# A change to a kernel

A Trainium2 kernel in raw Bass. Each change is traced through the code before it is run; then its result is given, and at the end why.

## The inputs

From the reference program:

~~~python
kernel_name = 'mk_conv_preact_d4_conv_nchw1024_r4_d78267'
~~~

The reference program's inputs, by name, type and shape:

~~~text
x: float32 [8, 256, 32, 32]
L0_conv_in_proj_w: float32 [768, 256]
L0_conv_in_proj_b: float32 [768]
L0_conv_dw_w: float32 [256, 1, 3]
L0_conv_dw_b: float32 [256]
L0_conv_dbc_w: float32 [34, 256]
L0_conv_dbc_b: float32 [34]
L0_conv_A_log: float32 [2, 8]
L0_conv_Dparam: float32 [2]
L0_conv_mobius: float32 [2, 4]
L0_conv_out_proj_w: float32 [256, 256]
L0_conv_out_proj_b: float32 [256]
L1_conv_gate_w: float32 [8, 256]
L1_conv_w1: float32 [8, 256, 256]
L1_conv_w2: float32 [8, 256, 256]
L1_conv_w3: float32 [8, 256, 256]
L2_conv_ow1: float32 [512, 256, 3, 3]
L2_conv_ob1: float32 [512]
L2_conv_w1: float32 [64, 256, 1, 1]
L2_conv_g1: float32 [64]
L2_conv_b1: float32 [64]
L2_conv_m1: float32 [64]
L2_conv_v1: float32 [64]
L2_conv_ow2: float32 [128, 64, 3, 3]
L2_conv_ob2: float32 [128]
L2_conv_w2: float32 [64, 64, 3, 3]
L2_conv_g2: float32 [64]
L2_conv_b2: float32 [64]
L2_conv_m2: float32 [64]
L2_conv_v2: float32 [64]
L2_conv_ow3: float32 [128, 64, 3, 3]
L2_conv_ob3: float32 [128]
L2_conv_w3: float32 [256, 64, 1, 1]
L2_conv_g3: float32 [256]
L2_conv_b3: float32 [256]
L2_conv_m3: float32 [256]
L2_conv_v3: float32 [256]
L3_conv_weights: float32 [256, 64]
~~~

## The kernel

This version passes the check below. Parts that the changes do not touch are left out, as marked.

~~~python
from contextlib import ExitStack
import concourse.bass as bass
from concourse import mybir
F32 = mybir.dt.float32
BF16 = mybir.dt.bfloat16
F32R = mybir.dt.float32r
ALU = mybir.AluOpType
ACT = mybir.ActivationFunctionType
AX = mybir.AxisListType.X
P = 128
B = 8
C = 256
KC = C // P
SIDE = 32
N = SIDE * SIDE
NT = N // P
HALF = 512
NH = N // HALF
PAD = SIDE + 2
HEADS = 2
S = 8
# ... lines 22 to 34 left out
class Stage:
    def __init__(self, nc, ctx, tag):
        self.nc, self.ctx, self.tag, self.sems = nc, ctx, tag, {}
    def sb(self, name, shape, dt=F32):
        return self.ctx.enter_context(self.nc.sbuf_tensor(f"{self.tag}_{name}", shape, dt))
    def sem(self, name):
        if name not in self.sems:
            self.sems[name] = self.ctx.enter_context(self.nc.semaphore(f"{self.tag}_{name}"))
        return self.sems[name]
    def clear(self):
        for s in self.sems.values():
            self.nc.gpsimd.sem_clear(s)
# ... lines 47 to 49 left out
        self.eng, self.sem, self.n = eng, sem, 0
# ... lines 51 to 62 left out
def norm_spread(nc, dve, st, link, moments, psum, m=0):
    dve.wait_ge(st.sem("group_means"), m + 1)
    link(nc.vector.tensor_copy(moments[:, 0:KC, 3], psum[:, 0:KC]))
    link(nc.vector.tensor_tensor(moments[:, 0:KC, 4], moments[:, 0:KC, 0], moments[:, 0:KC, 3], ALU.subtract))
    link(nc.vector.tensor_tensor(moments[:, 0:KC, 4], moments[:, 0:KC, 4], moments[:, 0:KC, 4], ALU.mult))
    nc.vector.tensor_tensor(moments[:, 0:KC, 5], moments[:, 0:KC, 4], moments[:, 0:KC, 1],
                            ALU.add).then_inc(st.sem("spread_ready"), 1)
def norm_end(nc, dve, st, moments, psum, m=0):
    dve.wait_ge(st.sem("group_vars"), m + 1)
    nc.vector.tensor_scalar(moments[:, 0:KC, 6], psum[:, 8:8 + KC], GN_EPS, None,
                            ALU.add).then_inc(st.sem("var_eps"), 1)
    dve.wait_ge(st.sem("rstd"), m + 1)
def norm_stats_vector(nc, dve, st, link, x, stats, moments, psum, m=0):
# ... lines 76 to 78 left out
def norm_means_tensor(nc, pe, st, moments, average, psum, m=0):
    pe.wait_ge(st.sem("means_ready"), m + 1)
    nc.tensor.matmul(psum[:, 0:KC], average[:, :], moments[:, 0:KC, 2], start=True,
                     stop=True).then_inc(st.sem("group_means"), 1)
def norm_vars_tensor(nc, pe, st, moments, average, psum, m=0):
    pe.wait_ge(st.sem("spread_ready"), m + 1)
    nc.tensor.matmul(psum[:, 8:8 + KC], average[:, :], moments[:, 0:KC, 5], start=True,
                     stop=True).then_inc(st.sem("group_vars"), 1)
def norm_stats_tensor(nc, pe, st, moments, average, psum, m=0):
    norm_means_tensor(nc, pe, st, moments, average, psum, m)
    norm_vars_tensor(nc, pe, st, moments, average, psum, m)
def norm_stats_pool(nc, pool, st, moments, minus_half, m=0):
    pool.wait_ge(st.sem("var_eps"), m + 1)
    nc.gpsimd.tensor_tensor(moments[:, 0:KC, 7], moments[:, 0:KC, 6], minus_half[:, 0:KC],
# ... lines 93 to 100 left out
def image(ap, b):
    return ap[bass.ds(b, 1), :, :].rearrange("a (k p) n -> (a p) k n", p=P)
def build_scan_layer(nc, t, ps, xcur):
    with ExitStack() as ctx:
        st = Stage(nc, ctx, "l0")
        sem = st.sem
        sel = st.sb("sel", [3 * ROWS, ROWS, P], BF16)
        forward = st.sb("forward", [P, HEADS, NT, N], BF16)
        backward = st.sb("backward", [P, HEADS, NT, N], BF16)
        average = st.sb("average", [P, P])
        ident = st.sb("ident", [P, P])
        minus_half = st.sb("minus_half", [P, 4])
        in_w = st.sb("in_w", [P, KC, 3 * C])
        out_w = st.sb("out_w", [P, KC, C])
        dbc_w = st.sb("dbc_w", [P, KC, HEADS * DBC])
        in_b = st.sb("in_b", [P, 6])
        out_b = st.sb("out_b", [P, KC])
        dw_w = st.sb("dw_w", [P, KC, 3])
        dw_b = st.sb("dw_b", [P, KC])
        dbc_b = st.sb("dbc_b", [P, HEADS * DBC])
        decay = st.sb("decay", [P, HEADS, S])
        skip = st.sb("skip", [P, HEADS])
        with ExitStack() as own:
# ... lines 124 to 129 left out
            mob = so.sb("mob", [P, HEADS * 4])
            sc = so.sb("sc", [P, HEADS, 8])
# ... lines 132 to 144 left out
            rest = [
                (below[:, :], t["below"]), (average[:, :], t["average"]), (ident[:, :], t["ident"]),
# ... lines 147 to 151 left out
                (out_b[:, :], t["out_b"]),
# ... lines 153 to 155 left out
                (decay[:, :, :], t["L0_conv_A_log"].rearrange("h s -> (h s)").partition_broadcast(P).rearrange("p (h s) -> p h s", h=HEADS)),
                (skip[:, :], t["L0_conv_Dparam"].partition_broadcast(P)),
            ]
            with nc.Block() as block:
# ... lines 160 to 174 left out
                def _(pool):
                    nc.gpsimd.memset(minus_half[:, :], -0.5).then_inc(so.sem("const"), 1)
# ... lines 177 to 182 left out
                def _(dve):
                    link = Chain(dve, chain)
                    tt, ts, stt = nc.vector.tensor_tensor, nc.vector.tensor_scalar, nc.vector.scalar_tensor_tensor
                    dve.wait_ge(so.sem("const"), 3)
                    dve.wait_ge(loaded, 16 * n_loads)
                    m = mob[:, :].rearrange("p (h m) -> p h m", h=HEADS)
# ... lines 189 to 191 left out
                    link(stt(sc[:, :, 4], sc[:, :, 4], -1.0, sc[:, :, 4], ALU.mult, ALU.max))
# ... lines 193 to 197 left out
                    link(ts(sc[:, :, 3], sc[:, :, 3], 1e-6, None, ALU.add))
                    for h in range(HEADS):
                        a, b, c, d = (sc[:, h, j:j + 1] for j in range(4))
                        nr, ni, dr, di, u, v, den = (x[:, :] for x in w)
                        link(ts(nr, zx[:, :], a, b, ALU.mult, ALU.add))
                        link(ts(ni, zy[:, :], a, None, ALU.mult))
                        link(ts(dr, zx[:, :], c, d, ALU.mult, ALU.add))
# ... lines 205 to 207 left out
                        link(tt(den, den, u, ALU.add))
# ... lines 209 to 211 left out
                        link(tt(u, u, v, ALU.add))
# ... lines 213 to 217 left out
                        link(stt(score[:, :], v, 1.3, u, ALU.mult, ALU.add))
                        link(nc.vector.memset(counts[:, :, :], 0.0))
                        for c_ in range(NT):
                            mine = score[:, N + c_:N + c_ + 1]
                            lo, hi = c_ * P, (c_ + 1) * P
                            if c_:
                                link(ts(junk[:, 0:lo], score[:, 0:lo], mine, None, ALU.is_le, ALU.add,
                                        accum_out=counts[:, c_, 0:1]))
                            link(ts(junk[:, lo:N], score[:, lo:N], mine, None, ALU.is_lt, ALU.add,
                                    accum_out=counts[:, c_, 1:2]))
                            link(stt(junk[:, 0:P], score[:, lo:hi], mine, below[:, :], ALU.is_equal, ALU.mult))
                            link(nc.vector.tensor_reduce(counts[:, c_, 2:3], junk[:, 0:P], AX, ALU.add))
                        link(nc.vector.tensor_reduce(rank[:, :], counts[:, :, :], AX, ALU.add))
                        if h:
                            dve.wait_ge(so.sem("ranks_used"), h)
                        for c_ in range(NT):
                            link(ts(forward[:, h, c_, :], token[:, 0:N], rank[:, c_:c_ + 1], None, ALU.is_equal))
                            last = ts(diag[:, c_, :], ident[:, :], rank[:, c_:c_ + 1], None, ALU.mult)
# ... lines 236 to 243 left out
                def _(pe):
                    pe.wait_ge(so.sem("const"), 3)
                    for h in range(HEADS):
# ... lines 247 to 254 left out
        moments = st.sb("moments", [P, KC, 8])
        xf = st.sb("xf", [P, KC, N])
        dbc = st.sb("dbc", [P, NT, HEADS, DBC])
        sp_t = st.sb("sp_t", [P, 6, NT, HEADS])
        rows = st.sb("rows", [P, NT, HEADS, ROWS])
        rows_rest = st.sb("rows_rest", [P, NT, HEADS, ROWS])
        rows3 = st.sb("rows3", [P, NT, HEADS, 3, ROWS], BF16)
        turned = st.sb("turned", [P, N])
        ssm_xt3 = st.sb("ssm_xt3", [P, HEADS * 3 * N // 2])
        ssm = ssm_xt3[:, 0:KC * (N + 2)].rearrange("p (k n) -> p k n", k=KC)
        xt3 = ssm_xt3[:, :].bitcast(BF16).rearrange("p (h a n) -> p h a n", h=HEADS, a=3)
        res = st.sb("res", [P, 2, KC, N])
        gate = st.sb("gate", [P, 2, KC, N])
        rows_p = st.sb("rows_p", [3 * ROWS, 2, HEADS, N], BF16)
        xp = st.sb("xp", [P, 2, HEADS, N])
        dbx = st.sb("dbx", [P, 2, N])
# ... lines 271 to 277 stand in the diff
                 + [("project", 4, j) for j in range(NH)] + [("move_x", 0, 0), ("project", 5, 0), ("move_x", 0, 1),
                                                            ("project", 5, 1)]
                 + [("move_rows", h, j) for h in range(HEADS) for j in range(NH)]
                 + [("move_x", 1, j) for j in range(NH)])
        PREPARE_DVE = (2, 4, 5, 6, 7, 8, 9, 10)
        PREPARE_PE = [(n + 1) * 54 // 48 - n * 54 // 48 for n in range(3 * STEPS)]
        def bank(g):
# ... lines 285 to 293 left out
        def run(steps, count):
            for _ in range(count):
                next(steps, None)
        def scan_block(scan_b, prepare_b, norm_b, even):
            scan, prepare, norm = scan_b is not None, prepare_b is not None, norm_b is not None
            mine, other = (0, 1) if even else (1, 0)
            with nc.Block() as block:
                @block.sync
                def _(sp):
                    if norm:
                        if prepare:
# ... lines 305 to 321 stand in the diff
                            if s == 0:
                                ins = nc.gpsimd.tensor_copy(acc[:, h, :], seen[:, i % 2, :])
                            else:
                                pool.wait_ge(sem("summed"), i)
                                ins = nc.gpsimd.tensor_tensor(acc[:, h, :], acc[:, h, :], seen[:, i % 2, :], ALU.add)
                            ins.then_inc(sem("summed"), 1)
                    if norm:
                        norm_stats_pool(nc, pool, st, moments, minus_half)
                @block.scalar
                def _(act):
                    def project(m, j):
                        g = await_filled(act, "project", m, j)
                        part = (ssm[:, m, 1 + j * HALF:1 + (j + 1) * HALF] if m < 2 else
                                (res if m < 4 else gate)[:, other, m % 2, j * HALF:(j + 1) * HALF])
                        nc.scalar.activation(part, ps[:, bank(g):bank(g) + HALF], ACT.Silu,
                                             bias=in_b[:, m:m + 1]).then_inc(read(g), 1)
                        return g
                    def conv_silu(k):
                        act.wait_ge(sem("conv_ready"), k + 1)
                        nc.scalar.activation(xf[:, k, :], xf[:, k, :], ACT.Silu,
                                             bias=dw_b[:, k:k + 1]).then_inc(sem("xf_ready"), 1)
# ... lines 343 to 348 left out
                    def gate_silu(k):
                        for j in range(NH):
                            g = project(4 + k, j)
                            act.wait_ge(read(g), g // 2 + 1)
                            part = gate[:, other, k, j * HALF:(j + 1) * HALF]
                            nc.scalar.activation(part, part, ACT.Silu).then_inc(sem("gate_ready"), 1)
                    def moved_x(h, j):
                        g = await_filled(act, "move_x", h, j)
                        nc.scalar.activation(xp[:, other, h, j * HALF:(j + 1) * HALF], ps[:, bank(g):bank(g) + HALF],
                                             ACT.Copy).then_inc(read(g), 1)
                    if prepare:
# ... lines 360 to 377 left out
                        for j in range(NH):
# ... lines 379 to 381 left out
                            part = gate[:, other, 1, j * HALF:(j + 1) * HALF]
                            nc.scalar.activation(part, part, ACT.Silu).then_inc(sem("gate_ready"), 1)
                            if j == 0:
                                act.wait_ge(sem("dt_decay"), 1)
                                nc.scalar.activation(rows[:, :, :, 0:S], rows[:, :, :, 0:S],
                                                     ACT.Exp).then_inc(sem("decay_ready"), 1)
                        for h in range(HEADS):
                            for j in range(NH):
                                g = await_filled(act, "move_rows", h, j)
                                nc.scalar.activation(rows_p[:, other, h, j * HALF:(j + 1) * HALF],
                                                     ps[0:3 * ROWS, bank(g):bank(g) + HALF],
                                                     ACT.Copy).then_inc(read(g), 1)
# ... lines 394 to 404 stand in the diff
                    tt, ts, stt = nc.vector.tensor_tensor, nc.vector.tensor_scalar, nc.vector.scalar_tensor_tensor
                    def preparation():
                        dve.wait_ge(sem("border"), 2)
                        for k in range(KC):
                            for j in range(NH):
                                g = ORDER.index(("project", k, j))
                                dve.wait_ge(read(g), g // 2 + 1)
                            link(ts(xf[:, k, :], ssm[:, k, 0:N], dw_w[:, k, 0:1], None, ALU.mult))
                            link(stt(xf[:, k, :], ssm[:, k, 1:N + 1], dw_w[:, k, 1:2], xf[:, k, :], ALU.mult, ALU.add))
                            stt(xf[:, k, :], ssm[:, k, 2:N + 2], dw_w[:, k, 2:3], xf[:, k, :], ALU.mult,
                                ALU.add).then_inc(sem("conv_ready"), 1)
                            yield
                        for h in range(HEADS):
# ... lines 418 to 430 left out
                            tt(flat, ps[:, bank(g):bank(g) + NT * HEADS * DBC].rearrange("p (t r) -> p t r", t=NT),
                               dbc_b[:, :].unsqueeze(1).to_broadcast([P, NT, HEADS * DBC]), ALU.add).then_inc(read(g), 1)
                            dve.wait_ge(read(g), g // 2 + 1)
                            raw = dbc[:, :, :, 0]
                            stt(sp_t[:, 0, :, :], raw, -1.0, raw, ALU.mult, ALU.min).then_inc(sem("minus_abs"), 1)
                            yield
                        dve.wait_ge(sem("soft_exp"), 1)
                        ts(sp_t[:, 2, :, :], sp_t[:, 1, :, :], 1.0, None, ALU.add).then_inc(sem("one_plus"), 1)
                        yield
                        dve.wait_ge(sem("soft_ln"), 1)
                        link(ts(sp_t[:, 4, :, :], sp_t[:, 2, :, :], -1.0, None, ALU.add))
                        link(ts(sp_t[:, 5, :, :], sp_t[:, 4, :, :], 0.0, None, ALU.is_equal))
                        link(tt(sp_t[:, 4, :, :], sp_t[:, 4, :, :], sp_t[:, 5, :, :], ALU.add))
                        link(nc.vector.reciprocal(sp_t[:, 4, :, :], sp_t[:, 4, :, :]))
                        link(tt(sp_t[:, 3, :, :], sp_t[:, 3, :, :], sp_t[:, 5, :, :], ALU.add))
                        link(tt(sp_t[:, 3, :, :], sp_t[:, 3, :, :], sp_t[:, 1, :, :], ALU.mult))
                        link(tt(sp_t[:, 3, :, :], sp_t[:, 3, :, :], sp_t[:, 4, :, :], ALU.mult))
                        link(stt(sp_t[:, 0, :, :], raw, 0.0, sp_t[:, 3, :, :], ALU.max, ALU.add))
                        for h in range(HEADS):
                            dt = sp_t[:, 0, :, h].unsqueeze(2).to_broadcast([P, NT, S])
                            a = decay[:, h, :].unsqueeze(1).to_broadcast([P, NT, S])
                            link(tt(rows[:, :, h, 0:S], dt, a, ALU.mult))
                            link(tt(rows[:, :, h, S:2 * S], dt, dbc[:, :, h, 1:1 + S], ALU.mult))
                            link(nc.vector.tensor_copy(rows[:, :, h, 2 * S:3 * S], dbc[:, :, h, 1 + S:1 + 2 * S]))
                        nc.vector.memset(sp_t[:, 4, 0, 0:1], 0.0).then_inc(sem("dt_decay"), 1)
                        yield
                        dve.wait_ge(sem("decay_ready"), 1)
                        split_vector(nc, link, [rows3[:, :, :, i, :] for i in range(3)], rows[:, :, :, :],
                                     rows_rest[:, :, :, :]).then_inc(sem("rows3_ready"), 1)
                    def norm_of_next():
# ... lines 461 to 477 stand in the diff
                            dve.wait_ge(sem("db_used"), i + 1)
                            dve.wait_ge(sem("da_spread"), i + 1)
                            nc.vector.tensor_tensor_scan(states[:, i % 2, :], ps[:, 0:2 * HALF], dbx[:, i % 2, :], 0.0,
                                                         ALU.mult, ALU.add).then_inc(sem("da_used"), 1)
                            dve.wait_ge(sem("da_used"), i + 1)
                            dve.wait_ge(sem("c_spread"), i + 1)
                            if i >= 2:
                                dve.wait_ge(sem("summed"), i - 1)
                            tt(seen[:, i % 2, :], ps[:, 4 * HALF:6 * HALF], states[:, i % 2, :],
                               ALU.mult).then_inc(sem("seen_ready"), 1)
# ... lines 488 to 513 stand in the diff
                        g = ORDER.index(name)
                        if g >= 2:
                            pe.wait_ge(read(g), g // 2)
                        return g
                    def project(m, j):
                        g = group("project", m, j)
                        for k in range(KC):
                            ins = nc.tensor.matmul(ps[:, bank(g):bank(g) + HALF], in_w[:, k, m * P:(m + 1) * P],
# ... lines 522 to 525 left out
                    def turn(h, j):
                        pe.wait_ge(sem("xf_ready"), h + 1)
                        g = group("turn", h, j)
                        for c_ in range(NT // NH):
                            lo = (j * (NT // NH) + c_) * P
                            ins = nc.tensor.transpose(ps[:, bank(g) + c_ * P:bank(g) + (c_ + 1) * P],
                                                      xf[:, h, lo:lo + P], ident[:, :])
# ... lines 533 to 546 left out
                    def preparation():
# ... lines 548 to 556 left out
                        for c_ in range(NT):
                            for k in range(KC):
                                lo = bank(g) + c_ * HEADS * DBC
                                ins = nc.tensor.matmul(ps[:, lo:lo + HEADS * DBC], xf[:, k, c_ * P:(c_ + 1) * P],
# ... lines 561 to 573 left out
                        for h in range(HEADS):
# ... lines 575 to 587 left out
                    prep = preparation() if prepare else iter(())
                    if scan:
                        for i in range(STEPS):
                            h, s = divmod(i, S)
                            for n, (q, at, ready, used) in enumerate(((S + s, 2, "db_spread", "db_used"),
                                                                      (s, 0, "da_spread", "da_used"),
                                                                      (2 * S + s, 4, "c_spread", "seen_ready"))):
                                if i:
                                    pe.wait_ge(sem(used), i)
                                for j in range(NH):
                                    lo = (at + j) * HALF
                                    ins = nc.tensor.matmul(ps[:, lo:lo + HALF], sel[:, q, :],
                                                           rows_p[:, mine, h, j * HALF:(j + 1) * HALF],
                                                           start=True, stop=True)
# ... lines 602 to 615 stand in the diff
                    for h in range(HEADS):
                        for j in range(NH):
                            if scan:
                                pe.wait_ge(sem("yt3_ready"), h + 1)
                                lo = (4 + 2 * h + j) * HALF
                                for c_ in range(NT):
                                    for i in range(3):
# ... lines 623 to 644 stand in the diff
        with nc.Fori(0, B // 2 - 1) as pair:
            scan_block(pair * 2, pair * 2 + 1, pair * 2 + 2, True)
            scan_block(pair * 2 + 1, pair * 2 + 2, pair * 2 + 3, False)
        scan_block(B - 2, B - 1, None, True)
        scan_block(B - 1, None, None, False)
def split_pair(nc, link, high, low, full):
    link(nc.vector.tensor_copy(high, full))
    return nc.vector.tensor_tensor(low, full, high.bitcast(F32), ALU.subtract)
PRODUCTS = ((0, 0), (0, 1), (1, 0))
def build_expert_layer(nc, t, ps, src, dst):
    with ExitStack() as ctx:
        st = Stage(nc, ctx, "l1")
        sem = st.sem
# ... lines 658 to 660 left out
        average = st.sb("average", [P, P])
        ident = st.sb("ident", [P, P], BF16)
        minus_half = st.sb("minus_half", [P, 4])
        index = st.sb("index", [P, E])
        with ExitStack() as own:
            staged = own.enter_context(nc.sbuf_tensor("w_staged", [P, 2, KC, E, C], F32))
            loads = [
                (gate_w[:, :, :], t["gate_w"].rearrange("(k p) e -> p k e", p=P)),
                (sel[:, :, :], t["sel_experts"].bitcast(BF16)), (average[:, :], t["average"]),
                (ident[:, :], t["ident_bf16"].bitcast(BF16)), (index[:, :], t["index"].partition_broadcast(P)),
            ]
            weights = ((w1, "w1"), (w3, "w3"), (w2, "w2"))
            with nc.Block() as block:
# ... lines 674 to 691 left out
                def _(pool):
                    nc.gpsimd.memset(minus_half[:, :], -0.5).then_inc(sem("const"), 1)
# ... lines 694 to 699 left out
        moments = st.sb("moments", [P, KC, 8])
# ... lines 701 to 711 left out
        mixed = st.sb("mixed", [P, HALF])
# ... lines 713 to 725 left out
        with nc.Fori(0, B // EXPERT_IMGS) as turn:
            b0 = turn * EXPERT_IMGS
            with nc.Block() as block:
                @block.sync
                def _(sp):
                    for m in range(EXPERT_IMGS + 1):
                        if m < EXPERT_IMGS:
                            if m >= 2:
                                sp.wait_ge(sem(f"stored{m - 2}"), 16)
                            sp.dma_start(x[:, m % 2], image(src, b0 + m)).then_inc(sem(f"x_loaded{m}"), 16)
                        if m:
                            sp.wait_ge(sem("new_x"), NH * KC * m)
                            sp.dma_start(image(dst, b0 + m - 1), x[:, (m - 1) % 2]).then_inc(sem(f"stored{m - 1}"), 16)
                    for m in range(max(0, EXPERT_IMGS - 2), EXPERT_IMGS):
                        sp.wait_ge(sem(f"stored{m}"), 16)
                @block.gpsimd
                def _(pool):
                    for m in range(EXPERT_IMGS):
                        norm_stats_pool(nc, pool, st, moments, minus_half, m)
# ... lines 745 to 768 left out
                def _(dve):
                    link = Chain(dve, sem("dve_chain"))
                    tt, ts, stt = nc.vector.tensor_tensor, nc.vector.tensor_scalar, nc.vector.scalar_tensor_tensor
                    def spread(v):
                        return v.unsqueeze(2).to_broadcast([P, NT, E])
                    def choose(m):
                        dve.wait_ge(sem("exped"), m + 1)
                        link(nc.vector.tensor_reduce(best[:, :, 1], prob[:, :, :], AX, ALU.add))
# ... lines 777 to 781 left out
                        for r in range(2):
                            link(nc.vector.tensor_reduce(best[:, :, 2 + r], left[:, :, :], AX, ALU.max))
                            link(tt(work[:, :, :], left[:, :, :], spread(best[:, :, 2 + r]), ALU.not_equal))
                            link(stt(work[:, :, :], work[:, :, :], float(E), idx, ALU.mult, ALU.add))
                            link(nc.vector.tensor_reduce(best[:, :, 4], work[:, :, :], AX, ALU.min))
                            link(tt(first[:, :, :], idx, spread(best[:, :, 4]), ALU.is_equal))
                            link(stt(left[:, :, :], first[:, :, :], -2.0, left[:, :, :], ALU.mult, ALU.add))
                            link(tt(first[:, :, :], first[:, :, :], prob[:, :, :], ALU.mult))
                            link(tt(comb[:, :, :], comb[:, :, :], first[:, :, :], ALU.add))
                        link(tt(best[:, :, 5], best[:, :, 2], best[:, :, 3], ALU.add))
# ... lines 792 to 795 left out
                    def router(part, m):
# ... lines 797 to 799 left out
                        elif part == "spread":
                            norm_spread(nc, dve, st, link, moments, small, m)
                        elif part == "end":
                            norm_end(nc, dve, st, moments, small, m)
# ... lines 804 to 814 left out
                    def new_x(k):
                        m, j, _, _ = steps[k]
                        dve.wait_ge(sem("down_done"), k + 1)
                        for c in range(KC):
                            part = x[:, m % 2, c, j * HALF:(j + 1) * HALF]
                            nc.vector.tensor_tensor(part, bank(5 + c), part, ALU.add).then_inc(sem("new_x"), 1)
                    for i, (m, j, e, f) in enumerate(steps):
# ... lines 822 to 826 left out
                        tt(mixed[:, :], act1[:, i % 2, :], weight[:, (i // KC) % 2, :], ALU.mult).then_inc(sem("mixed_ready"), 1)
# ... lines 828 to 838 left out
                def _(pe):
# ... lines 840 to 881 left out
                    def down(i):
                        m, j, e, f = steps[i]
                        pe.wait_ge(sem("split_ready"), i + 1)
                        if e == 0 and f == 0 and i:
                            pe.wait_ge(sem("new_x"), KC * (i // (E * KC)))
# ... lines 887 to 901 left out
class Coordinates:
# ... lines 903 to 905 left out
    def vector(self, nc, link, i, off, bias, grid):
        stt, ts = nc.vector.scalar_tensor_tensor, nc.vector.tensor_scalar
# ... lines 908 to 912 left out
    def stored(self, q, i):
# ... lines 914 to 918 left out
def build_offsets_1(nc, t, ps, xcur, dense, coords):
    with ExitStack() as ctx:
        st = Stage(nc, ctx, "o1")
        sem = st.sem
# ... lines 923 to 925 left out
        average = st.sb("average", [P, P])
        minus_half = st.sb("minus_half", [P, 4])
        pad = st.sb("pad", [P, IMGS, 2, KC, PAD, PAD], F32R)
        with ExitStack() as own:
# ... lines 930 to 936 left out
            with nc.Block() as block:
# ... lines 938 to 947 left out
                def _(pool):
                    nc.gpsimd.memset(minus_half[:, :], -0.5).then_inc(sem("const"), 1)
# ... lines 950 to 954 left out
        moments = st.sb("moments", [P, KC, 8])
        co = Coordinates(st, P)
        kinds = [(m, k, y) for m in range(IMGS) for k in range(KC) for y in range(2)]
        with nc.Fori(0, B // IMGS) as turn:
            b0 = turn * IMGS
            with nc.Block() as block:
                @block.sync
                def _(sp):
                    for m in range(IMGS):
                        sp.dma_start(x[:, m], image(xcur, b0 + m)).then_inc(sem(f"x_loaded{m}"), 16)
                    for m in range(IMGS):
                        sp.wait_ge(sem("xn_ready"), KC * (m + 1))
                        sp.dma_start(dense[bass.ds((b0 + m) * C, C), :].rearrange("(k p) n -> p k n", p=P),
                                     x[:, m]).then_inc(sem("stored"), 16)
                    for i, (m, k, y) in enumerate(kinds):
                        sp.wait_ge(sem("coords_ready"), i + 1)
                        for q in range(P // BLK):
                            blk = (b0 + m) * (C // BLK) + k * (P // BLK) + q
                            sp.dma_start(coords[bass.ds(blk, 1), y, :, :, :].rearrange("a s p n -> (a p) s n"),
                                         co.stored(q, i)).then_inc(sem(f"coords_stored{i}"), 16)
                    for i in range(len(kinds)):
                        sp.wait_ge(sem(f"coords_stored{i}"), 16 * (P // BLK))
                    sp.wait_ge(sem("stored"), 16 * IMGS)
# ... lines 978 to 1021 left out
def build_gather(nc, t, ps, dense, coords, gathered, blocks, tag):
    with ExitStack() as ctx:
        st = Stage(nc, ctx, tag)
        sem = st.sem
# ... lines 1026 to 1034 left out
        res = st.sb("res", [P, 2, HALF])
# ... lines 1036 to 1054 left out
        with nc.Fori(0, blocks // (SETS * UNITS)) as turn:
            n0 = turn * (SETS * UNITS)
            with nc.Block() as block:
                @block.sync
                def _(sp):
# ... lines 1060 to 1067 left out
                    for r in range(SETS * NH):
                        s, j = divmod(r, NH)
                        sp.wait_ge(sem("res_ready"), r + 1)
                        sp.dma_start(gathered[bass.ds((n0 + s * UNITS) * BLK, P), j * HALF:(j + 1) * HALF],
                                     res[:, r % 2, :]).then_inc(sem(f"stored{r}"), 16)
                    for r in range(SETS * NH):
                        sp.wait_ge(sem(f"stored{r}"), 16)
                @block.scalar
                def _(act):
                    def evacuate(r):
                        act.wait_ge(sem("folded"), NG * (r + 1))
                        if r >= 2:
                            act.wait_ge(sem(f"stored{r - 2}"), 16)
                        nc.scalar.activation(res[:, r % 2, :], ps[:, (6 + r % 2) * HALF:(7 + r % 2) * HALF],
                                             ACT.Copy).then_inc(sem("res_ready"), 1)
                    for i in range(n):
# ... lines 1084 to 1087 left out
                        nc.scalar.activation(wts[:, i % WB, :, :].rearrange("p y n -> p (y n)"), ps[:, lo:lo + 2 * HALF],
                                             ACT.Abs, bias=index[:, 0:1]).then_inc(sem("distance_ready"), 1)
# ... lines 1090 to 1093 left out
                def _(dve):
                    for i in range(n + 1):
                        if i < n:
                            dve.wait_ge(sem("distance_ready"), i + 1)
                            nc.vector.tensor_scalar(wts[:, i % WB, :, :], wts[:, i % WB, :, :], 1.0, -1.0, ALU.min,
                                                    ALU.add).then_inc(sem("weights_ready"), 1)
# ... lines 1100 to 1151 left out
def batch_norm_setup(nc, dve, link, sem, cols, out, minus_half):
# ... lines 1153 to 1172 left out
def build_middle(nc, t, ps, gathered, dense, coords, n):
    with ExitStack() as ctx:
        st = Stage(nc, ctx, f"o{n}")
        sem = st.sem
# ... lines 1177 to 1182 left out
        minus_half = st.sb("minus_half", [P, 1])
# ... lines 1184 to 1192 left out
        with nc.Block() as block:
# ... lines 1194 to 1198 left out
            def _(pool):
                nc.gpsimd.memset(minus_half[:, :], -0.5).then_inc(sem("const"), 1)
# ... lines 1201 to 1205 left out
                nc.gpsimd.tensor_tensor(bn[:, 3:4], bn[:, 2:3], minus_half[:, :], ALU.pow).then_inc(sem("bn_root"), 1)
            @block.vector
            def _(dve):
                dve.wait_ge(sem("loaded"), 16 * len(loads))
                link = Chain(dve, sem("dve_chain"))
                batch_norm_setup(nc, dve, link, sem, cols[:, :].unsqueeze(2), bn[:, :].unsqueeze(2), minus_half)
        st.clear()
        rows = HALF // SIDE
        with nc.Fori(0, B // PASS) as turn:
            b0 = turn * PASS
            with nc.Block() as block:
                @block.sync
                def _(sp):
# ... lines 1219 to 1228 left out
                    for m in range(PASS):
                        b = b0 + m
                        sp.wait_ge(sem("h_ready"), 4 * (m + 1))
                        sp.dma_start(dense[bass.ds(b * CM, CM), :].rearrange("p (y w) -> p y w", w=SIDE),
                                     stack[0:CM, m, 1:SIDE + 1, 1:SIDE + 1]).then_inc(sem("stored"), 16)
                        sp.wait_ge(sem("coords_ready"), m + 1)
                        for q in range(P // BLK):
                            y, half = divmod(q, 2)
                            sp.dma_start(coords[bass.ds(b * 2 + half, 1), y, :, :, :].rearrange("a s p n -> (a p) s n"),
                                         co.stored(q, m)).then_inc(sem(f"coords_stored{m}"), 16)
                    for m in range(PASS):
                        sp.wait_ge(sem(f"coords_stored{m}"), 16 * (P // BLK))
                    sp.wait_ge(sem("stored"), 16 * PASS)
# ... lines 1242 to 1293 left out
def build_last(nc, t, ps, xcur, gathered, out):
    with ExitStack() as ctx:
        st = Stage(nc, ctx, "l3")
        sem = st.sem
# ... lines 1298 to 1301 left out
        average = st.sb("average", [P, P])
        minus_half = st.sb("minus_half", [P, 4])
# ... lines 1304 to 1306 left out
        moments = st.sb("moments", [P, KC, 8])
# ... lines 1308 to 1313 left out
        with nc.Block() as block:
# ... lines 1315 to 1320 left out
            def _(pool):
                nc.gpsimd.memset(minus_half[:, :], -0.5).then_inc(sem("const"), 1)
                pool.wait_ge(sem("const"), 1)
                pool.wait_ge(sem("bn_var"), 1)
                nc.gpsimd.tensor_tensor(bn[:, 3], bn[:, 2], minus_half[:, 0:KC], ALU.pow).then_inc(sem("bn_root"), 1)
            @block.vector
            def _(dve):
                dve.wait_ge(sem("loaded"), 16 * len(loads))
                link = Chain(dve, sem("dve_chain"))
                batch_norm_setup(nc, dve, link, sem, cols, bn, minus_half)
        st.clear()
        with nc.Fori(0, B) as b:
            with nc.Block() as block:
                @block.sync
                def _(sp):
                    sp.dma_start(h[:, :], gathered[bass.ds(b * CM, CM), :]).then_inc(sem("h_loaded"), 16)
                    sp.dma_start(x[:, :, :], image(xcur, b)).then_inc(sem("x_loaded"), 16)
                    sp.wait_ge(sem("new_x"), KC)
                    sp.dma_start(image(out, b), x[:, :, :]).then_inc(sem("stored"), 16)
                    sp.wait_ge(sem("stored"), 16)
# ... lines 1341 to 1350 left out
                def _(dve):
# ... lines 1352 to 1360 left out
                    for m in range(KC):
                        dve.wait_ge(sem("last_ready"), m + 1)
                        tt(x[:, m, :], ps[:, m * N:(m + 1) * N], x[:, m, :], ALU.add).then_inc(sem("new_x"), 1)
# ... lines 1364 to 1383 left out
def kernel_program(nc, t, out):
    with ExitStack() as ctx:
        def dram(name, shape, dt=F32):
            return nc.dram_tensor(name, shape, dt, kind="Internal").ap()
        ps = ctx.enter_context(nc.psum_tensor("ps", [P, 8 * HALF], F32))
        xcur = dram("xcur", (B, C, N))
# ... lines 1390 to 1488 left out
~~~

## The check

Each version is built for the chip and then run in the instruction-level simulator with its race detector on. The run must end, and the outputs must be finite and agree with the reference within bounds. A version can fail by a data race, a semaphore race, a deadlock, NaN or inf, wrong values, a read of memory that it has not written, or a refusal by the build. The simulator fills memory that was never written with NaN and refuses most reads of bytes that still belong to an earlier tile. The race detector takes semaphore waits and drains, with what follows from them, as order. Queue order serves between TensorE's matmuls and transposes, except in the row-tile case below; on another engine it does not order a compute instruction's write after an earlier compute instruction's read, whatever the distance. It also counts as data races, when nothing orders them, two engines on one PSUM bank and 32-partition quadrant, reads included; two matmuls from different row tiles of one tiling mode into one bank and quadrant; and two Pool instructions in which different Q7 cores both read or both write the same 16 partitions, the cores being counted from each operand's start partition. A wait on an engine's compute instruction covers its earlier compute instructions. Most reads of SBUF or PSUM bytes last written under another tensor's name are refused, padding included.

## Change 1, to the kernel above

~~~diff
--- before.py
+++ after.py
@@ -271,7 +271,8 @@
         states = st.sb("states", [P, 2, N])
         seen = st.sb("seen", [P, 2, N])
         acc = st.sb("acc", [P, HEADS, N])
-        silu_out, old_x, mixed, rest_y = dbx, states, seen, dbx[:, 0, :]
+        silu_out, old_x, mixed, rest_y = dbx, acc, seen, dbx[:, 0, :]
+        stored = [ctx.enter_context(nc.semaphore(f"l0_stored_{n}")) for n in ("even", "odd")]
         STEPS = HEADS * S
         ORDER = ([("project", m, j) for m in range(3) for j in range(NH)] + [("turn", 0, j) for j in range(NH)]
                  + [("project", 3, j) for j in range(NH)] + [("dbc", 0, 0)] + [("turn", 1, j) for j in range(NH)]
@@ -305,17 +306,23 @@
                             await_filled(sp, "project", 5, 1)
                         sp.dma_start(xn[:, :, :], image(t["x"], norm_b)).then_inc(sem("x_loaded"), 16)
                     if scan:
-                        sp.wait_ge(sem("seen_ready"), STEPS)
+                        sp.wait_ge(sem("y_turned"), HEADS)
                         sp.dma_start(old_x[:, :, :], image(t["x"], scan_b)).then_inc(sem("old_x_loaded"), 16)
-                        sp.wait_ge(sem("new_x"), KC)
-                        sp.dma_start(image(xcur, scan_b), old_x[:, :, :]).then_inc(sem("stored"), 16)
-                        sp.wait_ge(sem("stored"), 16)
+                        for j in range(NH):
+                            sp.wait_ge(sem("new_x"), KC * (j + 1))
+                            half = slice(j * HALF, (j + 1) * HALF)
+                            sp.dma_start(image(xcur, scan_b)[:, :, half], old_x[:, :, half]).then_inc(stored[mine], 16)
+                        if not prepare:
+                            sp.wait_ge(stored[mine], 16 * NH)
                 @block.gpsimd
                 def _(pool):
+                    if not scan and not prepare:
+                        nc.gpsimd.memset(acc[:, 0, 0:1], 0.0).then_inc(stored[mine], 16 * NH)
                     if prepare:
                         nc.gpsimd.memset(ssm[:, :, 0:1], 0.0).then_inc(sem("border"), 1)
                         nc.gpsimd.memset(ssm[:, :, N + 1:N + 2], 0.0).then_inc(sem("border"), 1)
                     if scan:
+                        pool.wait_ge(stored[other], 16 * NH)
                         for i in range(STEPS):
                             h, s = divmod(i, S)
                             pool.wait_ge(sem("seen_ready"), i + 1)
@@ -394,11 +401,12 @@
                         for j in range(NH):
                             moved_x(1, j)
                     if scan:
-                        for m in range(KC):
-                            act.wait_ge(sem("out_projected"), m + 1)
-                            lo = m * N
-                            nc.scalar.activation(silu_out[:, m, :], ps[:, lo:lo + N], ACT.Silu,
-                                                 bias=out_b[:, m:m + 1]).then_inc(sem("out_ready"), 1)
+                        for j in range(NH):
+                            for m in range(KC):
+                                act.wait_ge(sem("out_projected"), j * KC + m + 1)
+                                lo = m * N + j * HALF
+                                nc.scalar.activation(silu_out[:, m, j * HALF:(j + 1) * HALF], ps[:, lo:lo + HALF], ACT.Silu,
+                                                     bias=out_b[:, m:m + 1]).then_inc(sem("out_ready"), 1)
                 @block.vector
                 def _(dve):
                     link = Chain(dve, sem("dve_chain"))
@@ -461,17 +469,23 @@
                         dve.wait_ge(sem("x_loaded"), 16)
                         norm_begin(nc, st, link, xn, stats, moments)
                         yield
-                        norm_spread(nc, dve, st, link, moments, ps[:, 0:HALF])
+                        norm_spread(nc, dve, st, link, moments, ps[:, 4 * HALF:5 * HALF])
                         yield
-                        norm_end(nc, dve, st, moments, ps[:, 0:HALF])
+                        norm_end(nc, dve, st, moments, ps[:, 4 * HALF:5 * HALF])
                         for k in range(KC):
                             normalise(nc, xn[:, k, :], xn[:, k, :], moments, k).then_inc(sem("xn_ready"), 1)
+                    def skip_term(h):
+                        dve.wait_ge(sem("summed"), (h + 1) * S)
+                        stt(acc[:, h, :], xp[:, mine, h, :], skip[:, h:h + 1], acc[:, h, :], ALU.mult,
+                            ALU.add).then_inc(sem("y_ready"), 1)
                     prep = preparation() if prepare else iter(())
                     norms = norm_of_next() if norm else iter(())
                     if scan:
                         for i in range(STEPS):
                             h, s = divmod(i, S)
                             run(prep, PREPARE_DVE.count(i))
+                            if i == S + 2:
+                                skip_term(0)
                             dve.wait_ge(sem("db_spread"), i + 1)
                             tt(dbx[:, i % 2, :], ps[:, 2 * HALF:4 * HALF], xp[:, mine, h, :],
                                ALU.mult).then_inc(sem("db_used"), 1)
@@ -488,26 +502,33 @@
                     run(prep, 99)
                     if scan:
                         for h in range(HEADS):
-                            dve.wait_ge(sem("summed"), (h + 1) * S)
-                            stt(acc[:, h, :], xp[:, mine, h, :], skip[:, h:h + 1], acc[:, h, :], ALU.mult,
-                                ALU.add).then_inc(sem("y_ready"), 1)
-                        for h in range(HEADS):
+                            if h:
+                                skip_term(h)
                             dve.wait_ge(sem("y_turned"), h + 1)
                             lo = h * N
                             split_vector(nc, link, [xt3[:, h, i, :] for i in range(3)], ps[:, lo:lo + N],
                                          rest_y).then_inc(sem("yt3_ready"), 1)
                             dve.wait_ge(sem("yt3_ready"), h + 1)
-                    run(norms, 3)
+                    run(norms, 1)
+                    for h in range(HEADS if scan else 0):
+                        for j in range(NH):
+                            dve.wait_ge(sem("y_moved"), h * NH + j + 1)
+                            lo = (4 + 2 * h + j) * HALF
+                            half = slice(j * HALF, (j + 1) * HALF)
+                            link(tt(mixed[:, h, half], ps[:, lo:lo + HALF], gate[:, mine, h, half], ALU.mult))
+                            tt(mixed[:, h, half], mixed[:, h, half], res[:, mine, h, half],
+                               ALU.add).then_inc(sem("mixed"), 1)
+                            if (h, j) == (1, 0):
+                                run(norms, 1)
+                    run(norms, 2)
                     if scan:
-                        for h in range(HEADS):
-                            dve.wait_ge(sem("y_moved"), h + 1)
-                            lo = (4 + 2 * h) * HALF
-                            link(tt(mixed[:, h, :], ps[:, lo:lo + N], gate[:, mine, h, :], ALU.mult))
-                            tt(mixed[:, h, :], mixed[:, h, :], res[:, mine, h, :], ALU.add).then_inc(sem("mixed"), 1)
                         dve.wait_ge(sem("old_x_loaded"), 16)
-                        for m in range(KC):
-                            dve.wait_ge(sem("out_ready"), m + 1)
-                            tt(old_x[:, m, :], old_x[:, m, :], silu_out[:, m, :], ALU.add).then_inc(sem("new_x"), 1)
+                        for j in range(NH):
+                            half = slice(j * HALF, (j + 1) * HALF)
+                            for m in range(KC):
+                                dve.wait_ge(sem("out_ready"), j * KC + m + 1)
+                                tt(old_x[:, m, half], old_x[:, m, half], silu_out[:, m, half],
+                                   ALU.add).then_inc(sem("new_x"), 1)
                 @block.tensor
                 def _(pe):
                     def group(*name):
@@ -602,14 +623,16 @@
                                 ins.then_inc(sem(ready), 1)
                                 run(prep, PREPARE_PE[3 * i + n])
                     run(prep, 99)
+                    def turn_y(h):
+                        pe.wait_ge(sem("y_ready"), h + 1)
+                        for c_ in range(NT):
+                            lo = h * N + c_ * P
+                            ins = nc.tensor.transpose(ps[:, lo:lo + P], acc[:, h, c_ * P:(c_ + 1) * P], ident[:, :])
+                        ins.then_inc(sem("y_turned"), 1)
                     if scan:
+                        pe.wait_ge(sem("da_used"), STEPS)
+                        turn_y(0)
                         pe.wait_ge(sem("seen_ready"), STEPS)
-                        for h in range(HEADS):
-                            pe.wait_ge(sem("y_ready"), h + 1)
-                            for c_ in range(NT):
-                                lo = h * N + c_ * P
-                                ins = nc.tensor.transpose(ps[:, lo:lo + P], acc[:, h, c_ * P:(c_ + 1) * P], ident[:, :])
-                            ins.then_inc(sem("y_turned"), 1)
                         if prepare:
                             for g in (len(ORDER) - 2, len(ORDER) - 1):
                                 pe.wait_ge(read(g), g // 2 + 1)
@@ -623,22 +646,29 @@
                                         ins = nc.tensor.matmul(ps[:, lo:lo + HALF], xt3[:, h, i, c_ * P:(c_ + 1) * P],
                                                                backward[:, h, c_, j * HALF:(j + 1) * HALF],
                                                                start=(c_ == 0 and i == 0), stop=(c_ == NT - 1 and i == 2))
-                                if j == NH - 1:
-                                    ins.then_inc(sem("y_moved"), 1)
-                            if norm and h == 1 and j == 0:
-                                norm_means_tensor(nc, pe, st, moments, average, ps[:, 0:HALF])
+                                ins.then_inc(sem("y_moved"), 1)
+                                if (h, j) == (0, 0):
+                                    turn_y(1)
+                            if norm and (h, j) == (1, 0):
+                                if scan:
+                                    pe.wait_ge(sem("mixed"), 1)
+                                norm_means_tensor(nc, pe, st, moments, average, ps[:, 4 * HALF:5 * HALF])
                     if norm:
-                        norm_vars_tensor(nc, pe, st, moments, average, ps[:, 0:HALF])
+                        norm_vars_tensor(nc, pe, st, moments, average, ps[:, 4 * HALF:5 * HALF])
                     if scan:
-                        pe.wait_ge(sem("mixed"), HEADS)
-                        for m in range(KC):
-                            for j in range(NH):
+                        for j in range(NH):
+                            pe.wait_ge(sem("mixed"), NH + j + 1)
+                            for m in range(KC):
                                 for k in range(KC):
                                     lo = m * N + j * HALF
                                     ins = nc.tensor.matmul(ps[:, lo:lo + HALF], out_w[:, k, m * P:(m + 1) * P],
                                                            mixed[:, k, j * HALF:(j + 1) * HALF],
                                                            start=(k == 0), stop=(k == KC - 1))
-                            ins.then_inc(sem("out_projected"), 1)
+                                ins.then_inc(sem("out_projected"), 1)
+            if scan:
+                nc.gpsimd.sem_clear(stored[other])
+                if not prepare:
+                    nc.gpsimd.sem_clear(stored[mine])
             st.clear()
         scan_block(None, None, 0, False)
         scan_block(None, 0, 1, False)
~~~

### Trace

1. The hunks in order.
 - Buffers: `old_x` moves from `states` to `acc`; two layer-wide semaphores `stored[0]` and `stored[1]` appear.
 - Sync and Pool: the old x load waits for `y_turned` 2; xcur is stored in two halves without a wait unless it is the last scan block; Pool seeds `stored` once and waits on `stored[other]`.
 - ACT: the output Silu goes half by half.
 - DVE, norm: scratch moves from bank 0 to bank 4; `skip_term` is factored out.
 - DVE, tail: `skip_term(0)` at i = 10, mixing per half, norm stages interleaved, output add per half.
 - PE, turn: `turn_y(0)` comes early and `turn_y(1)` follows the (0,0) product.
 - PE, tail: `y_moved` counts 4, means follow (1,0), projection runs per half; `sem_clear` of `stored` after the block.

2. Do the `stored` counts line up across blocks? Block A is `scan_block(None, None, 0, False)`, so mine=1, and the memset raises stored[1] to 32. Block B (scan None, prepare 0) touches neither. The first loop block has mine=0, other=1: Pool passes at stored[1]=32, the two stores raise stored[0] to 32, and stored[1] is cleared. The second has other=0: it waits for stored[0]=32, raises stored[1] to 32, and clears stored[0]. The next trip enters with stored[1] at 32 or rising to it. Block B-2 waits on stored[1] and raises stored[0]. The last waits on stored[0], raises stored[1], SP waits for its 32, and both are cleared. Every trip balances.

3. Can a clear meet an outstanding increment? `stored[other]` is cleared only after a block in which Pool waited for the full 32. `stored[mine]` may still rise across the block end, but only the next block clears it. `st.clear()` covers `st.sems`, and these two are outside that dictionary. Two DMAs share one semaphore, but the wait is for their total, so the Trainium skill's DMA-page warning about intermediate counts does not bite. The clear is issued where `st.clear()` clears semaphores used by all engines, with block boundaries around it.

4. Is the Pool memset with `then_inc(..., 32)` legal? The Trainium skill's overview says compute semaphores go by 1. No printed line of the passing code adds more than 1 from a compute engine. Whether the builder treats this as a rule is not shown; a residual build risk remains. The memset itself writes SBUF `acc`, legal for Pool, and the first DMA on stored[1] comes after its clear to 0.

5. Can `acc` be overwritten while the previous block's store reads it? The next writer is Pool's `tensor_copy(acc[:, 0, :])`, behind `pool.wait_ge(stored[other], 32)`. `skip_term` follows `summed`, and the new load follows `y_turned` 2, which follows `y_ready` 2; all descend from that wait. Within a block the load starts after both transposes have read `acc`. Closed.

6. `skip_term(0)` at i = 10 waits for `summed` 8. DVE has already given `seen_ready` 10, so Pool reaches 8 unaided. It writes `acc[:, 0]` while Pool may write `acc[:, 1]` for i = 8 and 9: disjoint. Heads give `y_ready` 1 and later 2.

7. `turn_y(0)` writes columns 0..1023, banks 0 and 1. Their last reader is scan i = 15, and `da_used` 16 is waited for. DVE may still read banks 4 and 5 for `seen`: different banks. Does the early split overwrite something live? `rest_y` is `dbx[:, 0, :]`, last read by scan i = 14; DVE's wait for `y_turned` 1 descends from `da_used` 16. The ssm reads were earlier in preparation and are covered too.

8. `turn_y(1)` writes banks 2 and 3, last read as db products; `seen_ready` 16 was waited for before. It needs `y_ready` 2: after `yt3_ready` 1, DVE runs `skip_term(1)`, needing only `summed` 16. No cycle. DVE then splits banks 2 and 3 while PE fills bank 5. Products (h,j) use banks 4, 5, 6, 7; the two final `read(g)` waits still precede them. The body of `bank(g)` is left out.

9. Norm on bank 4: the (0,0) product was there. PE waits `mixed` 1, whose first `tt` read that bank and was linked. The means matmul writes columns 0:2. DVE has run `norm_begin` by `run(norms, 1)`, so `means_ready` does not depend on the later means. At DVE (1,0), `mixed` reaches 3, then `norm_spread` waits `group_means`, which PE issues after `y_moved` 3. PE then fills bank 7 and waits `spread_ready`; the variance matmul reuses bank 4 after the spread read. `norm_end` comes in `run(norms, 2)`, stage 3, and the extra next is harmless. Without scan the stages are 1 then 2, still three in all. Pool reaches the root after its scan loop.

10. Mixing: `mixed` aliases `seen`. Before (0,0), DVE waited `summed` 16, so Pool has finished reading. The in-place second `tt` follows a linked first; the halves are disjoint. Counts are 1, 2, 3, 4. Projection j=0 waits 3, so half 0 of both heads exists; j=1 waits 4, issued by DVE after the spread, which needs only the means. No deadlock.

11. Projection writes banks 0 and 2, then 1 and 3. Splits freed them at `yt3_ready` 2. ACT reads 0 and 2 after counts 1 and 2, while PE fills 1 and 3; ACT's second half uses counts 3 and 4. ACT writes `silu_out` over `dbx`, whose `rest_y` use ended before `yt3_ready` 2.

12. Output: DVE waits `old_x_loaded`, then `out_ready` 1..4 in ACT's order (half, channel block). `new_x` 2 releases half 0, 4 releases half 1; the store of half 0 does not overlap the writes to half 1. The slice ranges cover 0..511 and 512..1023 of both channel blocks. All images' stores are complete when the layer ends, by Pool's wait in the last block and SP's own.

13. Nothing found fails on a traced schedule. The riskiest new access is the xcur store reading `acc` across a block boundary, closed by `pool.wait_ge(stored[other], 16 * NH)`. The remaining doubt is the increment of 32 from a memset. A pass is the forecast.

Verdict before the run: it passes the check (chance of passing: 83 in 100).

### Result

The version passed the check.

## Why change 1 passed

A near version failed with a data race:

~~~text
RaceCondition: Single-core race (core 0)
READ(l0_minus_half) without proper synchronization with prior op WRITE(l0_minus_half) which is Pool instruction #10, but this READ is only synchronized with Pool instructions through #9.
Prior Instruction I-478 :  PL Memset out=[dt.float32@l0_minus_half_set:[[4, 128], [1, 4]]] mode=Const constant=3204448256  update:S[l0_stored_odd]+=32
Current Instruction I-480 :  PL TensorTensor wait:S[l0_var_eps]>=1 out=[dt.float32@l0_moments_set+7:[[16, 128], [8, 2]]] in=[dt.float32@l0_moments_set+6:[[16, 128], [8, 2]], dt.float32@l0_minus_half_set:[[4, 128], [1, 2]]] op=AluOpType.pow  update:S[l0_rstd]++1
~~~

From that version to this one:

~~~diff
--- before.py
+++ after.py
@@ -318,5 +318,5 @@
                 def _(pool):
                     if not scan and not prepare:
-                        nc.gpsimd.memset(minus_half[:, :], -0.5).then_inc(stored[mine], 16 * NH)
+                        nc.gpsimd.memset(acc[:, 0, 0:1], 0.0).then_inc(stored[mine], 16 * NH)
                     if prepare:
                         nc.gpsimd.memset(ssm[:, :, 0:1], 0.0).then_inc(sem("border"), 1)
@@ -668,4 +668,6 @@
             if scan:
                 nc.gpsimd.sem_clear(stored[other])
+                if not prepare:
+                    nc.gpsimd.sem_clear(stored[mine])
             st.clear()
         scan_block(None, None, 0, False)
~~~

The place most easily broken is the seed in the first block: a Pool memset whose only purpose is to raise `stored[mine]` by 32. What it writes matters. Here it is `memset(acc[:, 0, 0:1], 0.0)`. That block has no scan, so nothing in it touches `acc`. The next use is Pool's `tensor_copy(acc[:, h, :], ...)` in the first scanning block, behind `pool.wait_ge(stored[other], 16 * NH)`; there `other` is 1, the semaphore this memset raised.

The near version wrote `minus_half` instead. `norm_stats_pool` reads `minus_half` in the same block, and its instruction waits only for `l0_var_eps`. The message names the pair: memset I-478, Pool instruction #10, and the `pow` I-480, synchronized only through #9. The same -0.5 was rewritten, but the access still needed order. The deciding rule comes from the message: on Pool, an earlier write followed by a read needs a wait that covers that write, or an explicit drain between them. In this version, `minus_half` is written in setup only.

On a chip. No chip run of this version is shown, and a pass in the simulator leaves that open.

The trace in hindsight. The forecast was right. Steps 2 and 5 decided it, by the 32 counts and Pool's wait before `acc` is reused. Step 4 judged the memset's increment and memory, but never asked which later Pool access its target meets; the near version failed there. Step 3 is false in "only the next block clears it": the last block clears `stored[mine]` itself, after SP waits for 32. The pass settles step 4's doubt: the build takes an increment of 32, and the near message prints `update:S[l0_stored_odd]+=32`. Steps 7 and 8 rest partly on the left-out body of `bank(g)`.

To carry over. When a dummy Pool instruction is added only to seed a semaphore, check its target operand against later Pool readers in the same block, and find the wait that covers it before the target's next use.
